# A change to a kernel

A Trainium2 kernel in raw Bass. Each change is traced through the code before it is run; then its result is given, and at the end why.

## The inputs

From the reference program:

~~~python
kernel_name = 'mk_gps_d1_gnn_r8_819f4f'
~~~

The reference program's inputs, by name, type and shape:

~~~text
x: float32 [6250, 256]
src: int32 [100000]
dst: int32 [100000]
L0_gnn_Wq: float32 [256, 256]
L0_gnn_Wk: float32 [256, 256]
L0_gnn_Wv: float32 [256, 256]
L0_gnn_Wo: float32 [256, 256]
L0_gnn_gamma: float32 [256]
L0_gnn_beta: float32 [256]
L0_mix_Wqkv: float32 [256, 768]
L0_mix_Wout: float32 [256, 256]
L0_mix_gamma: float32 [256]
L0_ffn_attention_mask: float32 [8, 1, 1, 512]
L0_ffn_wr: float32 [256, 1]
L0_ffn_br: float32 [1]
L0_ffn_w1: float32 [256, 1024]
L0_ffn_b1: float32 [1024]
L0_ffn_w2: float32 [1024, 256]
L0_ffn_b2: float32 [256]
~~~

## The kernel

This version passes the check below. Parts that the changes do not touch are left out, as marked.

~~~python
from contextlib import ExitStack
import numpy as np
import concourse.bass as bass
from concourse import mybir
F32 = mybir.dt.float32
BF16 = mybir.dt.bfloat16
I32 = mybir.dt.int32
ALU = mybir.AluOpType
ACT = mybir.ActivationFunctionType
AX = mybir.AxisListType.X
P = 128
N, D = 6250, 256
E = 100000
HEADS, DH = 8, 32
FF = 4 * D
NB = -(-N // P)
# ... lines 17 to 22 left out
TURNS = STEPS // GROUP
# ... lines 24 to 30 left out
AW = HEADS * HW
KVW = D + AW
SLOTS = 3 * GROUP
BANK = 512
# ... lines 35 to 43 left out
        self.eng, self.sem, self.base, self.n, self.turn, self.per = eng, sem, 0, 0, None, 0
# ... lines 45 to 47 left out
    def inc(self, ins):
        ins.then_inc(self.sem, 1)
        self.n += 1
    def wait(self):
        self.eng.wait_ge(self.sem, self.now())
    def link(self, ins):
        self.inc(ins)
        self.wait()
# ... lines 56 to 92 left out
def ds(start, size):
    return bass.ds(start, size)
def need(eng, sem, value):
    if not isinstance(value, int) or value > 0:
        eng.wait_ge(sem, value)
# ... lines 98 to 101 left out
def prepare_phase(nc, m, a):
# ... lines 103 to 126 left out
    CT = by_step(take(SROWS * CW))
    BNST = take(6 * NB).rearrange("p (b k) -> p b k", b=NB)
# ... lines 129 to 135 stand in the diff
    TOP, TOPT = take(D), take(2)
    DIAG = take(D).rearrange("p (k c) -> p k c", k=2)
    assert take.at <= m.arena.shape[1]
    last1 = lambda v: v.rearrange("p (r o) -> p r o", o=1)
    FULL = TILES - 1
# ... lines 141 to 146 left out
    TAIL = NB - 7
    XTT = m.arena[:, 33 * D:40 * D].rearrange("p (u k t) -> p u k t", u=7, k=2)
    xt = lambda b: XT[:, b % 2, :, :] if b < TAIL else XTT[:, b - TAIL, :, :]
    FIRST = m.arena[:, 0:GROUP * KVW].rearrange("p (s c) -> p s c", s=GROUP)
    assert GROUP * KVW <= 33 * D
    with ExitStack() as ctx:
        sem = lambda n: m.sem(n)
        three_sems = lambda n: [m.sem(f"{n}{u}") for u in range(3)]
        PX = ctx.enter_context(nc.psum_tensor("PX", [P, 2, 512], F32))
        PP = ctx.enter_context(nc.psum_tensor("PP", [P, 2, 6 * D], F32))
        w_in, e_in, rows_in, end_set, end_in = (sem(n) for n in ("w_in", "e_in", "rows_in", "end_set", "end_in"))
        wp_in = [sem(f"wp_in{g}") for g in range(3)]
# ... lines 159 to 162 left out
        tab_known, tab_turned, tab_made, tab_out = (sem(n) for n in ("tab_known", "tab_turned", "tab_made", "tab_out"))
        ends_known, ends_out, ends_back, chunk_known, chunk_out = (sem(n) for n in (
# ... lines 165 to 175 stand in the diff
        block = ctx.enter_context(nc.Block())
        real = lambda b: 0 <= b < NB
        first_row = 9
        @block.sync
        def _(sp):
# ... lines 181 to 191 left out
            ends = a.dst[0:FULL * P].rearrange("(t e) -> t e", e=P)[:, P - 1:P]
# ... lines 193 to 209 left out
            def tables(s):
# ... lines 211 to 223 left out
                if 0 <= s - 14 < SROWS:
                    r = s - 14
                    sp.wait_ge(ends_out, 32)
                    sp.dma_start(G[:, r, :], m.ends_d[1 + r * P:1 + (r + 1) * P, :]
                                 .rearrange("(o g x) k -> g o (x k)", o=1, x=GROUP)
                                 .broadcast_to([P // GROUP, GROUP, 3 * GROUP])).then_inc(ends_back, 16)
                    sp.dma_start(BEFORE[:, r, :], m.ends_d[r * P:(r + 1) * P, :]
                                 .rearrange("(o g x) k -> g o (x k)", o=1, x=GROUP)[:, :, 0:3]
                                 .broadcast_to([P // GROUP, GROUP, 3])).then_inc(ends_back, 16)
                if s == 22:
                    sp.wait_ge(tab_out, 16)
                    sp.dma_start(m.TAB[:, :], m.tab_d[:, :].rearrange("(k r) p -> k (r p)", k=TABS)).then_inc(tab_out, 16)
# ... lines 236 to 244 stand in the diff
            def store_query(b):
                sp.wait_ge(q_made, b + 1)
                sp.dma_start(m.qs_d[b * P:(b + 1) * P, :], QM[:, b % 3, :]).then_inc(qs_out[b % 3], 16)
            for s in range(NB + 3):
                if s % 4 == 1 and s // 4 + 4 < PARTS:
                    rows(s // 4 + 4)
                if real(s):
                    sp.wait_ge(xn_made, s + 1)
                    sp.dma_start(m.xn_d[s * P:(s + 1) * P, :], XN[:, s % 3, :]).then_inc(xn_out[s % 3], 16)
                b = s - 1
                if real(b):
                    u = b % 2
                    sp.wait_ge(kv_copied, b + 1)
                    if b == 0:
# ... lines 259 to 265 stand in the diff
                    u = b % 3
                    sp.wait_ge(xb_made, b + 1)
                    sp.dma_start(m.xb_d[b * P:(b + 1) * P, :], XB[:, u, :]).then_inc(xb_out[u], 16)
                    if b < TAIL:
                        store_query(b)
                tables(s)
# ... lines 272 to 278 stand in the diff
            sp.wait_ge(tab_out, 32)
            sp.wait_ge(rel_out, 16 * SROWS)
            sp.wait_ge(chunk_out, 16)
            for u in range(3):
                last = 16 * len(range(u, NB, 3))
                sp.wait_ge(xn_out[u], last)
                sp.wait_ge(xb_out[u], last)
                sp.wait_ge(qs_out[u], last)
            for u in range(2):
# ... lines 288 to 294 stand in the diff
            pool.wait_ge(pad_made, 1)
            nc.gpsimd.memset(PADI[0:1, :], NB * P).then_inc(pad_made, 1)
# ... lines 297 to 302 left out
            nc.gpsimd.memset(m.ident[:, :], 0.0).then_inc(made, 1)
# ... lines 304 to 313 left out
            nc.gpsimd.affine_select(out=m.ident[:, :], in_=m.ident[:, :], compare_op=ALU.not_equal, fill=1.0,
# ... lines 315 to 324 left out
            for r in range(SROWS):
                for k, (out, rows) in enumerate(((DINT, m.dst_rows), (SINT, m.src_rows))):
                    nc.gpsimd.indirect_dma_start(
# ... lines 328 to 334 stand in the diff
                base(b)
            pool.wait_ge(xb_made, NB)
            pool.wait_ge(rows_placed, SROWS)
            for u in range(2):
                pool.wait_ge(kv_out[u], 16 * len(range(u, NB, 2)))
            for j in range(GROUP):
                nc.gpsimd.indirect_dma_start(
                    out=FIRST[:, j, :], out_offset=None, in_=m.kv_d[:, :],
                    in_offset=bass.IndirectOffsetOnAxis(ap=m.SRC[:, j:j + 1], axis=0)).then_inc(first_in, 16)
            pool.wait_ge(first_in, 16 * GROUP)
        @block.scalar
        def _(act):
            full = lambda v: v.rearrange("(o c) -> o c", o=1).broadcast_to([P, D])
            mix = a.L0_mix_Wqkv.rearrange("(k p) n -> p k n", p=P)
            for n, (out, src) in enumerate((
                (m.WP[:, :, 0:256], a.L0_gnn_Wk.rearrange("(k p) n -> p k n", p=P)),
# ... lines 351 to 362 stand in the diff
                (m.rows[:, 4, :], a.L0_ffn_wr.rearrange("c o -> o c").broadcast_to([P, D])),
                (m.brc[:, :], a.L0_ffn_br.rearrange("(o c) -> o c", o=1).broadcast_to([P, 1])),
                (m.b1c[:, :], a.L0_ffn_b1.rearrange("(k p) -> p k", p=P)),
            )
            def load_behind(k):
                out, src = behind[k]
                act.dma_start(out, src, allow_slow_non_contiguous=True).then_inc(w_in, 16)
# ... lines 370 to 379 left out
            def turned_copy(b):
                act.wait_ge(turned, b + 1)
                if b < TAIL + 2:
                    need(act, done, b - 1)
                if b == TAIL:
                    act.wait_ge(xb_made, 40)
                nc.scalar.activation(xt(b), PX[:, b % 2, 0:D].rearrange("p (k t) -> p k t", k=2), ACT.Copy).then_inc(xt_made, 1)
            def copy_kv(b):
                u = b % 2
                act.wait_ge(kv_made, b + 1)
                if b >= 2:
                    act.wait_ge(kv_out[u], b // 2 * 16)
                nc.scalar.activation(KV[:, u, 0:D], PP[:, u, 0:D], ACT.Copy)
                nc.scalar.activation(KV[:, u, D:KVW].rearrange("p (h w) -> p h w", w=HW)[:, :, 0:DH],
                                     PP[:, u, D:2 * D].rearrange("p (h d) -> p h d", d=DH), ACT.Copy).then_inc(kv_copied, 1)
            def copy_mk(b):
                u = b % 2
                act.wait_ge(mk_made, b + 1)
                nc.scalar.activation(m.QA[:, b * AW + AW:b * AW + AW + D], PP[:, u, 2 * D:3 * D], ACT.Copy)
                need(act, maxed, b - 1)
# ... lines 400 to 411 stand in the diff
            for s in range(NB + 1):
                if real(s):
                    turned_copy(s)
# ... lines 415 to 450 stand in the diff
                    pe.wait_ge(counted, 1)
                    nc.tensor.matmul(PX[:, 0, D:D + NB], m.ones[:, :], CUT, start=True, stop=True).then_inc(counted, 1)
                if b == 3:
                    pe.wait_ge(tab_known, 1)
                    nc.tensor.transpose(PX[0:TABS * SROWS, 1, D:D + P], TABF.rearrange("p k r -> p (k r)"),
                                        m.ident[:, :]).then_inc(tab_turned, 1)
            for s in range(NB + 1):
                b = s
                if real(b):
# ... lines 460 to 468 left out
                    for k in range(2):
                        ins = nc.tensor.transpose(PX[:, u, k * P:(k + 1) * P], XN[:, b % 3, k * P:(k + 1) * P], m.ident[:, :])
                    r = b - first_row
                    if 0 <= r < SROWS:
                        n = min(P, STEPS - r * P)
                        pe.wait_ge(rel_known, 1)
                        for k, rows in enumerate((DROW, SROW)):
                            ins = nc.tensor.transpose(PX[:, u, D + k * P:D + k * P + n], rows[0:n, r, :], m.ident[0:n, 0:n])
# ... lines 477 to 488 left out
            for b in range(TAIL, NB):
                products(b, 2, done, q_sub)
                if b == TAIL + 2:
                    pe.wait_ge(maxed, NB)
                    for k in range(2):
                        ins = nc.tensor.transpose(PX[:, 0, k * P:(k + 1) * P], TOP[:, k * P:(k + 1) * P], m.ident[:, :])
                    ins.then_inc(top_turned, 1)
                if b == TAIL + 4:
                    pe.wait_ge(diag_made, 2)
                    for k in range(2):
                        ins = nc.tensor.matmul(PX[:, 1, k * P:(k + 1) * P], m.ones[:, :], DIAG[:, k, :], start=True, stop=True)
                    ins.then_inc(spread, 1)
        @block.vector
        def _(dve):
# ... lines 503 to 554 left out
            head = lambda x: x.rearrange("p (h d) -> p h d", h=HEADS)
# ... lines 556 to 563 left out
            def invert(g):
                dve.wait_ge(stat_std, g + 1)
                nc.vector.reciprocal(m.rstd[:, begin[g]:begin[g + 1]], m.rstd[:, begin[g]:begin[g + 1]]).then_inc(stat_made, 1)
            def normal(b):
# ... lines 568 to 572 left out
                nc.vector.tensor_scalar(XN[:, u, :], X[:, b, :], m.stat[:, b, 0:1], m.rstd[:, b:b + 1],
                                        ALU.subtract, ALU.mult).then_inc(xn_made, 1)
            def query(b):
# ... lines 576 to 578 left out
                t.link(nc.vector.tensor_reduce(QR[:, 1, :], head(QM[:, u, :]), AX, ALU.add))
                t.link(nc.vector.reciprocal(QR[:, 1, :], QR[:, 1, :]))
                nc.vector.scalar_tensor_tensor(out=head(QM[:, u, :]), in0=head(QM[:, u, :]), scalar=SCALE,
# ... lines 582 to 590 stand in the diff
                    dve.wait_ge(qs_out[b % 3], b // 3 * 16)
                nc.vector.tensor_tensor(head(QM[:, b % 3, :]), q, over(QR[:, 0, :]), ALU.subtract).then_inc(q_sub, 1)
            def key_tops(b):
                u = b % 2
                dve.wait_ge(mk_copied, b + 1)
                need(dve, maxed, b)
                n = NLAST if b == NB - 1 else P
                nc.vector.tensor_tensor(TOP[0:n, :], TOP[0:n, :], MK[0:n, u, :], ALU.max).then_inc(maxed, 1)
# ... lines 599 to 688 left out
            for b in range(TAIL, NB):
                tops(b)
                if b == TAIL + 3:
                    dve.wait_ge(top_turned, 1)
                    t.link(nc.vector.tensor_reduce(TOPT, PX[:, 0, 0:D].rearrange("p (k t) -> p k t", k=2), AX, ALU.max))
                    for k in range(2):
                        nc.vector.tensor_scalar(DIAG[:, k, :], m.ident[:, :], TOPT[:, k:k + 1], None, ALU.mult).then_inc(diag_made, 1)
# ... lines 696 to 700 left out
def edge_phase(nc, m, a):
    RING = m.arena[:, 0:SLOTS * KVW].rearrange("p (s c) -> p s c", s=SLOTS)
    take = Carver(m.arena, SLOTS * KVW)
    spare = Carver(m.WP.rearrange("p k n -> p (k n)"))
    OHT = take(2 * 8 * P).rearrange("p (h j e) -> p h j e", h=2, j=8)
# ... lines 706 to 708 left out
    RAW, YM, AWAY, AT = take(4), take(HEADS), take(1), take(8)
# ... lines 710 to 726 stand in the diff
        PQ = ctx.enter_context(nc.psum_tensor("PQ", [P, 2, 2 * BANK], F32))
# ... lines 728 to 734 stand in the diff
        chunk_in = [sem(f"e_chunk{u}") for u in range(3)]
        q_out, mulled, scored, v_mulled, hot = (sem(n) for n in ("e_q", "e_mulled", "e_scored", "e_vmulled", "e_hot"))
        sc_turned, ends_made, ends_spread, subbed, exped, ex_turned = (sem(n) for n in (
            "e_scturned", "e_ends", "e_spread", "e_sub", "e_exp", "e_exturned"))
# ... lines 739 to 745 stand in the diff
        hot_b, placed, spaced = sem("e_hotb"), sem("e_placed"), sem("e_spaced")
# ... lines 747 to 778 left out
        def _(sp):
            def load_rel(i, h):
                sp.dma_start(REL[:, h, :, :], m.rel_rows[ds(i * GROUP + 8 * h, 8), :].rearrange("(o s) e -> o s e", o=1)
                             .broadcast_to([P, 8, P])).then_inc(rel_in[h], 16)
            def load_chunk(i, u):
                sp.dma_start(CT[:, u, :], m.chunk_d[ds(i * GROUP, GROUP), 0:XA0].rearrange("(o j) w -> o j w", o=1)
                             .broadcast_to([HEADS, GROUP, XA0])).then_inc(chunk_in[u], 16)
            def load_pairs(i):
                sp.dma_start(XA, m.chunk_d[ds(i * GROUP, GROUP), XA0:XA0 + P].rearrange("(o j) w -> o j w", o=1)
# ... lines 788 to 795 stand in the diff
                    load_rel(i + 1, 0)
                if at_least(i, 1) and at_most(i, MIX - 1):
                    sp.wait_ge(k_sub, i)
# ... lines 799 to 805 left out
                if at_least(i, 1) and at_most(i, TURNS - 1):
# ... lines 807 to 814 stand in the diff
            load_pairs(0)
# ... lines 816 to 822 stand in the diff
            def turn(i, k, u):
# ... lines 824 to 834 left out
            nc.gpsimd.memset(SAME, 0.0).then_inc(same, 1)
            for g in range(P // DH):
                pool.wait_ge(same, g + 1)
                nc.gpsimd.memset(SAME[g * DH:(g + 1) * DH, g * DH:(g + 1) * DH], 1.0).then_inc(same, 1)
# ... lines 839 to 938 left out
        def _(pe):
            def expand(i, q, j, start):
# ... lines 941 to 943 left out
                ins = nc.tensor.matmul(PQ[:, q % 2, j * D:(j + 1) * D], OHT[:, q // 2, 4 * (q % 2) + j, :],
# ... lines 945 to 969 left out
            def slot(grow, sums, at, to, extra, then_grow=None, then_sums=None, fill=0):
# ... lines 971 to 975 left out
                for j in range(4):
                    if j in extra:
                        extra[j]()
# ... lines 979 to 988 left out
                        mark(*sums, j, to[j])
# ... lines 990 to 996 stand in the diff
            def spread_ends(c):
# ... lines 998 to 1000 left out
            def turn_weights(c):
                pe.wait_ge(exped, c + 1)
                nc.tensor.transpose(PS_EX, EXI[:, 0:P], m.ident[:, :])
            def turn_factor(c):
# ... lines 1005 to 1030 stand in the diff
                k_part, more = at_most(i, TURNS - 1), at_most(i, TURNS - 2)
                late, soft = at_least(i, 2), at_least(i, 1) and at_most(i, TURNS)
                mix = at_least(i, 1) and at_most(i, MIX)
                c = i - 1
                old, new = third(i, 2, GROUP * KVW), third(i, 1, GROUP * KVW)
                grow = [(i, 2), (i, 3)] if k_part else [None, None]
# ... lines 1037 to 1039 left out
                extra = [{}, {}, {}, {}]
                at = rows_of(i, 2) if k_part else None
                to = banks_of(i - 2, 1) if late else None
                if soft:
# ... lines 1044 to 1055 stand in the diff
                at, to = slot(grow[1], sums[1], at, to, extra[1], grow[2], sums[2], quiet)
                if ending:
                    pe.wait_ge(mulled, 4 * TURNS - (1 if k_part else 0))
                at, to = slot(grow[2], sums[2], at, to, extra[2], grow[3], sums[3], int(ending))
                slot(grow[3], sums[3], at, to, extra[3], fill=int(ending))
# ... lines 1061 to 1070 left out
        def _(dve):
# ... lines 1072 to 1076 left out
            def multiply(i, k, u, q):
# ... lines 1078 to 1080 left out
                nc.vector.tensor_tensor(keys, PQ[:, q % 2, :].rearrange("p (j c) -> p j c", j=4), keys, ALU.mult).then_inc(mulled, 1)
            def add_up(i, u, q):
                dve.wait_ge(mulled, i * 4 + (q + 1))
                if q == 0:
                    need(dve, sc_turned, i)
                nc.vector.tensor_reduce(SC.rearrange("p (h j) -> p j h", h=HEADS)[:, 4 * q:4 * q + 4, :],
                                        quad(u, q)[:, :, 0:D].rearrange("p j (h d) -> p j h d", d=DH), AX, ALU.add).then_inc(scored, 1)
            def weigh(c, u, q):
# ... lines 1089 to 1091 left out
                values = quad(u, q)[:, :, D:KVW].rearrange("p j (h w) -> p j h w", w=HW)
                nc.vector.tensor_tensor(values, values, PS_EX.rearrange("p (h j o) -> p j h o", h=HEADS, o=1)[:, 4 * q:4 * q + 4, :, :]
# ... lines 1094 to 1105 stand in the diff
                cut = CT[:, u, CUT0:CUT0 + P + 1]
                t.link(nc.vector.tensor_tensor_scan(TOP, cut[:, 0:P], PS_SC, -BIG, ALU.add, ALU.max))
                t.link(nc.vector.tensor_tensor_scan(TOP[:, ::-1], cut[:, 1:P + 1][:, ::-1], TOP[:, ::-1], -BIG, ALU.add, ALU.max))
                nc.vector.tensor_tensor(ENDS, m.diag[:, :].rearrange("p (o x) -> p o x", o=1).broadcast_to([P, 2, GROUP]),
                                        TOP[:, 0:P:P - 1].rearrange("p (e o) -> p e o", o=1).broadcast_to([P, 2, GROUP]),
                                        ALU.mult).then_inc(ends_made, 1)
            def whole_top(t, c, u):
# ... lines 1113 to 1115 left out
                t.link(nc.vector.tensor_tensor(SPREAD, CT[:, u, EQ0:EQ0 + 8 * GROUP].rearrange("p (k x) -> p k x", k=4),
                                               PS_END.rearrange("p (o x) -> p o x", o=1).broadcast_to([P, 4, 2 * GROUP]), ALU.add))
# ... lines 1118 to 1129 left out
            def keep_alpha(c):
                dve.wait_ge(exped, c + 1)
                need(dve, f_made, c)
                nc.vector.scalar_tensor_tensor(out=YM, in0=m.pick[:, 0, :], scalar=EXI[:, P:P + 1], in1=m.pick[:, 1, :],
                                               op0=ALU.mult, op1=ALU.add).then_inc(y_made, 1)
            def open_bank(c):
                return step_values(nc, m, mybir.EngineType.DVE, TAB_OPEN, c * GROUP, 1, 10)[0]
            def rescale(c, v):
# ... lines 1138 to 1141 left out
                live = PA[:, ds(bank(v % 4), AW)].rearrange("p (h w) -> p h w", w=HW)
                nc.vector.tensor_tensor(live, live, FACTOR.rearrange("p (h o) -> p h o", o=1).broadcast_to([P, HEADS, HW]),
# ... lines 1144 to 1160 stand in the diff
                for k in range(2):
                    t.inc(nc.vector.tensor_scalar(w[:, k, :], w[:, k, :], MEAN[:, k:k + 1], None, ALU.subtract))
                t.wait()
            def turn(i, k, u):
                k_part, more = at_most(i, TURNS - 1), at_most(i, TURNS - 2)
                late, soft = at_least(i, 2), at_least(i, 1) and at_most(i, TURNS)
                mix = at_least(i, 1) and at_most(i, MIX)
                ends = isinstance(i, int) and i == TURNS
                c, (kc, v), o = i - 1, before(k, u, 1), (u + 1) % 3
                if k_part:
                    multiply(i, k, u, 0)
                if ends:
# ... lines 1173 to 1175 left out
                if ends:
                    context_turned()
                if k_part:
                    multiply(i, k, u, 1)
# ... lines 1180 to 1185 stand in the diff
                if soft:
                    keep_alpha(c)
                    hots(c)
                    weigh(c, v, 0)
                    opened = open_bank(c)
                if k_part:
                    multiply(i, k, u, 3)
                if soft:
# ... lines 1194 to 1214 stand in the diff
            with dve.Fori(2, TURNS // 3 - 1) as k:
                t.enter(k - 2, 27)
                for u in range(3):
                    turn(k * 3 + u, k, u)
                t.leave(TURNS // 3 - 3)
# ... lines 1220 to 1226 stand in the diff
    X2 = m.arena[:, 0:NB * DW].rearrange("p (b c) -> p b c", c=DW)
    take = Carver(m.arena, 17000)
    ring = lambda k, n: take(k * n).rearrange("p (u c) -> p u c", u=k)
    QI, NI, XB, BASE = (ring(4, D) for _ in range(4))
    AI, YG, YX = (ring(3, D) for _ in range(3))
    ATQ = ring(3, 2 * D)
# ... lines 1233 to 1236 left out
    AHEAD = 3
    EARLY = 6
    f = SearchTables(m)
    with ExitStack() as ctx:
        sem = lambda n: m.sem(n)
        four = lambda n: [m.sem(f"{n}{u}") for u in range(4)]
        PT = ctx.enter_context(nc.psum_tensor("POT", [P, 3, 512], F32))
        PO = ctx.enter_context(nc.psum_tensor("POO", [P, 4, 512], F32))
# ... lines 1245 to 1247 left out
        squared, rooted, inverted, scaled, summed, x1_made, spread = (sem(n) for n in (
# ... lines 1249 to 1313 left out
        def _(act):
# ... lines 1315 to 1325 left out
            def roots(t):
                lo, hi = (1 if t >= AHEAD else 2), (4 if t < NB else 2)
# ... lines 1328 to 1355 left out
        def _(pe):
            def turn(b):
# ... lines 1358 to 1362 left out
                for k in range(2):
                    ins = nc.tensor.transpose(PT[:, b % 3, k * P:(k + 1) * P], AI[:, b % 3, k * P:(k + 1) * P], m.ident[:, :])
                ins.then_inc(turned, 1)
            def mix(b):
# ... lines 1367 to 1373 left out
                for k in range(2):
                    ins = nc.tensor.matmul(PO[:, b % 4, D:2 * D], ATQ[:, b % 3, D + k * P:D + (k + 1) * P], m.Wmix[:, k, :],
# ... lines 1376 to 1383 left out
        def _(dve):
            t = Tally(dve, chain)
            def invert(c):
                lo, hi = (1 if c >= AHEAD else 2), (4 if c < NB else 2)
# ... lines 1388 to 1435 left out
def feed_forward_phase(nc, m, a):
    KT = -(-KEEP // P)
# ... lines 1438 to 1442 left out
    UP = 8
    f = SearchTables(m)
    take, spot = Carver(m.arena), Carver(m.arena, 17000)
    HOT = take(NB * P // 2, BF16).rearrange("p (b q) -> p b q", b=NB)
    PLACE = take(NB * KT // 2 + 1, BF16)[:, 0:NB * KT].rearrange("p (b t) -> p b t", b=NB)
    LIST = take(NB * KT, BF16).rearrange("p (b k t) -> p b k t", b=NB, k=2)
    XG = take(UP * DW).rearrange("p (b c) -> p b c", b=UP)
# ... lines 1450 to 1452 left out
    SIGN, BITS, TOP, LOW, RANKI, SLOTI, QI = (take(NB, I32) for _ in range(7))
# ... lines 1454 to 1461 left out
    HT = spot(8 * 512).rearrange("p (c t) -> p c t", c=8)
    XT = spot(2 * 512).rearrange("p (k t) -> p k t", k=2)
    with ExitStack() as ctx:
        sem = lambda n: m.sem(n)
        PH = ctx.enter_context(nc.psum_tensor("PFH", [P, 4, 512], F32))
        PY = ctx.enter_context(nc.psum_tensor("PFY", [P, 2, 512], F32))
        PX = ctx.enter_context(nc.psum_tensor("PFX", [P, 2, 512], F32))
        PS, PL = PX[:, 0, :], PX[:, 1, :]
        w_in, chain, counted, total, ties, tied = (sem(n) for n in ("f_win", "f_chain", "f_cnt", "f_tot", "f_ties", "f_tied"))
        placed, part_listed, hot, listed, token_made = (sem(n) for n in ("f_placed", "f_part", "f_hot", "f_listed", "f_token"))
        x_turned, x_copied, table_in = (sem(n) for n in ("f_xturned", "f_xcopied", "f_table"))
        h_made, h_act, y_made, y_taken, done, passed = (sem(n) for n in (
# ... lines 1474 to 1535 left out
        def _(pe):
# ... lines 1537 to 1543 left out
            for b in range(NB):
                if b % 7 == 0:
                    pe.wait_ge(hot, b // 7 + 1)
                ins = nc.tensor.matmul(PL[:, 0:2 * KT], HOT[:, b, :], LIST[:, b, :, :].rearrange("p k t -> p (k t)"),
                                       start=(b == 0), stop=(b == NB - 1))
            ins.then_inc(listed, 1)
            def turn(g):
                for j, t in enumerate(g):
                    pe.wait_ge(x_in[t % UP], (t // UP + 1) * 16)
                    for k in range(2):
                        ins = nc.tensor.transpose(PX[:, k, j * P:(j + 1) * P], XG[:, t % UP, k * P:(k + 1) * P], m.ident[:, :])
                ins.then_inc(x_turned, 1)
            def hidden(i, g):
                pe.wait_ge(x_copied, i * 2 + 2)
                for c in range(8):
                    need(pe, h_act, i * 8 + c - 3)
                    for k in range(2):
                        ins = nc.tensor.matmul(PH[:, c % 4, 0:width(g)], W1[:, k, c * P:(c + 1) * P], XT[:, k, 0:width(g)],
                                               start=(k == 0), stop=(k == 1))
                    ins.then_inc(h_made, 1)
            def out(i, g):
                pe.wait_ge(h_act, i * 8 + 8)
                for j, t in enumerate(g):
                    need(pe, y_taken, t - 1)
                    for c in range(8):
                        ins = nc.tensor.matmul(PY[0:rows(t), t % 2, 0:D], HT[:, c, j * P:j * P + rows(t)], W2[:, c, :],
# ... lines 1570 to 1580 left out
        def _(dve):
# ... lines 1582 to 1645 left out
            def finish(k):
# ... lines 1647 to 1655 left out
                nc.vector.scalar_tensor_tensor(out=RES[0:n, u, :], in0=TMP[0:n, u, :], scalar=WT[0:n, k:k + 1],
                                               in1=BG[0:n, u, :], op0=ALU.mult, op1=ALU.add).then_inc(done, 1)
            for k in range(KT):
                finish(k)
def build_program(nc, a):
    m = Mem()
    with ExitStack() as ctx:
        sb = lambda n, shape, dt=F32: ctx.enter_context(nc.sbuf_tensor(n, shape, dt))
        m.QA = sb("block_rows", [P, (NB + 1) * AW])
        m.arena = sb("arena", [P, SLOTS * KVW + 5280])
        m.WP = sb("w_project", [P, 2, 6 * D])
        m.Wo, m.Wout, m.Wmix = sb("w_o", [P, 2, D]), sb("w_out", [P, 2, D]), sb("w_mix", [P, 2, D])
# ... lines 1668 to 1670 left out
        m.ident, m.ones, m.upper = sb("ident", [P, P]), sb("ones", [P, P]), sb("upper", [P, P])
# ... lines 1672 to 1677 left out
        dram = lambda n, shape, dt=F32: nc.dram_tensor(n, shape, dt, kind="Internal").ap()
        m.dst_rows, m.src_rows = dram("dst_rows", [TILES, P], I32), dram("src_rows", [TILES, P], I32)
        m.rel_rows = dram("rel_rows", [STEPS, P], BF16)
# ... lines 1681 to 1688 stand in the diff
            m.sem = lambda name: used.append(nc.alloc_semaphore(name)) or used[-1]
# ... lines 1690 to 1708 left out
~~~

## The check

Each version is built for the chip and then run in the instruction-level simulator with its race detector on. The run must end, and the outputs must be finite and agree with the reference within bounds. A version can fail by a data race, a semaphore race, a deadlock, NaN or inf, wrong values, a read of memory that it has not written, or a refusal by the build. The simulator fills memory that was never written with NaN and refuses most reads of bytes that still belong to an earlier tile.

## Change 1, to the kernel above

~~~diff
--- before.py
+++ after.py
@@ -129,7 +129,7 @@
     pair = lambda n: take(2 * n).rearrange("p (u c) -> p u c", u=2)
     XN = take(3 * D).rearrange("p (u c) -> p u c", u=3)
     three = lambda n: take(3 * n).rearrange("p (u c) -> p u c", u=3)
-    MK, MV, KV = (pair(n) for n in (D, D, KVW))
+    MK, KV = (pair(n) for n in (D, KVW))
     QM, XB = three(D), three(D)
     XT = pair(D).rearrange("p u (k t) -> p u k t", k=2)
     QR = take(2 * HEADS).rearrange("p (s h) -> p s h", s=2)
@@ -165,11 +165,11 @@
             "ends_known", "ends_out", "ends_back", "chunk_known", "chunk_out"))
         pad_made, x_zeroed, rows_placed = sem("pad_made"), sem("x_zeroed"), sem("rows_placed")
         xn_made, turned, xt_made, done = (sem(n) for n in ("p_xn", "p_turned", "p_xt", "p_done"))
-        mv_copied, kv_copied, mk_copied, maxed = (sem(n) for n in ("p_mv", "p_kv", "p_mk", "p_max"))
+        kv_copied, mk_copied, maxed = (sem(n) for n in ("p_kv", "p_mk", "p_max"))
         q_sub, q_exp, q_made = (sem(n) for n in ("p_qsub", "p_qexp", "p_qmade"))
         xn_out = [sem(f"p_xno{u}") for u in range(3)]
-        kv_out, mk_out, mv_out = ([m.sem(f"{n}{u}") for u in range(2)] for n in ("p_kvo", "p_mko", "p_mvo"))
-        kv_made, mk_made, mv_made, first_in = (sem(n) for n in ("p_kvm", "p_mkm", "p_mvm", "p_first"))
+        kv_out, mk_out = ([m.sem(f"{n}{u}") for u in range(2)] for n in ("p_kvo", "p_mko"))
+        kv_made, mk_made, first_in = (sem(n) for n in ("p_kvm", "p_mkm", "p_first"))
         xb_out, qs_out = (three_sems(n) for n in ("p_xbo", "p_qso"))
         xb_made, ones_set = sem("p_xb"), sem("p_ones")
         top_turned, diag_made, spread = (sem(n) for n in ("p_topt", "p_diag", "p_spread"))
@@ -236,9 +236,6 @@
                 if s == 28:
                     sp.wait_ge(chunk_known, 1)
                     sp.dma_start(m.chunk_d[:, :].rearrange("(r p) w -> p r w", p=P), CT).then_inc(chunk_out, 16)
-            def store_value(b):
-                sp.wait_ge(mv_copied, b + 1)
-                sp.dma_start(m.mv_d[b * P:(b + 1) * P, :], MV[:, b % 2, :]).then_inc(mv_out[b % 2], 16)
             def store_key(b):
                 sp.wait_ge(mk_copied, b + 1)
                 sp.dma_start(m.mk_d[b * P:(b + 1) * P, :], MK[:, b % 2, :]).then_inc(mk_out[b % 2], 16)
@@ -259,7 +256,6 @@
                         sp.wait_ge(ones_set, 1)
                     sp.dma_start(m.kv_d[b * P:(b + 1) * P, :], KV[:, u, :]).then_inc(kv_out[u], 16)
                     if b < TAIL:
-                        store_value(b)
                         store_key(b)
                 b = s - 3
                 if real(b):
@@ -272,7 +268,6 @@
             for b in range(TAIL, NB):
                 store_key(b)
             for b in range(TAIL, NB):
-                store_value(b)
                 if b > TAIL:
                     store_query(b - 1)
             store_query(NB - 1)
@@ -288,7 +283,6 @@
                 last = 16 * len(range(u, NB, 2))
                 sp.wait_ge(kv_out[u], last)
                 sp.wait_ge(mk_out[u], last)
-                sp.wait_ge(mv_out[u], last)
         @block.gpsimd
         def _(pool):
             nc.gpsimd.memset(PADI[0:2, :], 0).then_inc(pad_made, 1)
@@ -328,7 +322,7 @@
                         out=out[:, r, :], out_offset=None, in_=rows[:, :],
                         in_offset=bass.IndirectOffsetOnAxis(ap=TI[:, r:r + 1], axis=0)).then_inc(rows_in, 16)
                 if r == 1:
-                    pool.wait_ge(w_in, 16 * 9)
+                    pool.wait_ge(w_in, 16 * 10)
                 if 1 <= r <= 3:
                     base(r - 1)
             for b in range(3, NB):
@@ -351,12 +345,12 @@
                 (m.WP[:, :, 256:512], a.L0_gnn_Wv.rearrange("(k p) n -> p k n", p=P)),
                 (m.WP[:, :, 512:768], a.L0_gnn_Wq.rearrange("(k p) n -> p k n", p=P)),
                 (m.WP[:, :, 768:1024], mix[:, :, D:2 * D]),
-                (m.WP[:, :, 1024:1280], mix[:, :, 2 * D:3 * D]),
-                (m.WP[:, :, 1280:1536], mix[:, :, 0:D]),
+                (m.WP[:, :, 1024:1280], mix[:, :, 0:D]),
             )):
                 act.dma_start(out, src, allow_slow_non_contiguous=True).then_inc(wp_in[n // 2], 16)
             behind = (
                 (m.Wo[:, :, :], a.L0_gnn_Wo.rearrange("(k p) n -> p k n", p=P)),
+                (m.Wmix[:, :, :], mix[:, :, 2 * D:3 * D]),
                 (m.Wout[:, :, :], a.L0_mix_Wout.rearrange("(k p) n -> p k n", p=P)),
                 (m.rows[:, 0, :], full(a.L0_gnn_gamma)), (m.rows[:, 1, :], full(a.L0_gnn_beta)),
                 (m.rows[:, 2, :], full(a.L0_mix_gamma)), (m.rows[:, 3, :], full(a.L0_ffn_b2)),
@@ -400,12 +394,6 @@
                 if b >= 2:
                     act.wait_ge(mk_out[u], b // 2 * 16)
                 nc.scalar.activation(MK[:, u, :], PP[:, u, 3 * D:4 * D], ACT.Copy).then_inc(mk_copied, 1)
-            def copy_mv(b):
-                u = b % 2
-                act.wait_ge(done, b + 1)
-                if b >= 2:
-                    act.wait_ge(mv_out[u], b // 2 * 16)
-                nc.scalar.activation(MV[:, u, :], PP[:, u, 4 * D:5 * D], ACT.Copy).then_inc(mv_copied, 1)
             def exps(b):
                 act.wait_ge(q_sub, b + 1)
                 nc.scalar.activation(QM[:, b % 3, :], QM[:, b % 3, :], ACT.Exp).then_inc(q_exp, 1)
@@ -415,36 +403,33 @@
                 roots_at(s)
                 b = s - 1
                 if 0 <= b < TAIL:
-                    copy_mv(b)
                     copy_kv(b)
                     copy_mk(b)
                 elif real(b):
                     copy_kv(b)
                 for k in range(3 * s, 3 * s + 3):
-                    if k < 9:
+                    if k < 10:
                         load_behind(k)
                 if 0 <= s - 2 < TAIL:
                     exps(s - 2)
             for b in range(TAIL, NB):
                 copy_mk(b)
             for b in range(TAIL, NB):
-                copy_mv(b)
                 if b > TAIL:
                     exps(b - 1)
             exps(NB - 1)
-            act.wait_ge(w_in, 16 * 9)
+            act.wait_ge(w_in, 16 * 10)
         @block.tensor
         def _(pe):
             pe.wait_ge(made, 12)
             def products(b, g, made_here, taken):
                 need(pe, taken, b - 1)
-                if g == 2:
-                    need(pe, mv_copied, b - 1)
+                lo, hi = g * 512, min((g + 1) * 512, 5 * D)
                 if b == 0:
-                    pe.wait_ge(wp_in[g], 16 * 2)
+                    pe.wait_ge(wp_in[g], 16 * (hi - lo) // D)
                 for k in range(2):
-                    ins = nc.tensor.matmul(PP[:, b % 2, g * 512:(g + 1) * 512], xt(b)[:, k, :],
-                                           m.WP[:, k, g * 512:(g + 1) * 512], start=(k == 0), stop=(k == 1))
+                    ins = nc.tensor.matmul(PP[:, b % 2, lo:hi], xt(b)[:, k, :],
+                                           m.WP[:, k, lo:hi], start=(k == 0), stop=(k == 1))
                 ins.then_inc(made_here, 1)
             def early(b):
                 if b == 0:
@@ -582,9 +567,8 @@
                                                in1=over(QR[:, 1, :]), op0=ALU.mult, op1=ALU.mult).then_inc(q_made, 1)
             def tops(b):
                 u = b % 2
-                q = head(PP[:, u, 5 * D:6 * D])
+                q = head(PP[:, u, 4 * D:5 * D])
                 dve.wait_ge(done, b + 1)
-                dve.wait_ge(mv_copied, b + 1)
                 need(dve, q_sub, b)
                 t.link(nc.vector.tensor_reduce(QR[:, 0, :], q, AX, ALU.max))
                 if b >= 3:
@@ -710,17 +694,19 @@
     assert take.at <= m.arena.shape[1]
     CT = spare(3 * XA0).rearrange("p (u w) -> p u w", u=3)
     XA = spare(P)
-    MK, KX = spare(D), spare(D)
+    KEYS = spare(2 * D)
+    MK, KX = KEYS[:, 0:D], KEYS[:, D:2 * D]
     SAME, RDEN, MEAN = spare(P), spare(2), spare(2)
-    MV = spare(2 * P + 2).rearrange("p (k w) -> p k w", k=2)
-    SUM = spare(2 * P + 2).rearrange("p (k w) -> p k w", k=2)
+    XN = spare(D + 1)
+    SUM = spare(2 * D + 2).rearrange("p (k w) -> p k w", k=2)
     SC, TOP, EXI = spare(P), spare(P), spare(P + 1)
     FACTOR = spare(HEADS)
     ENDS = spare(2 * GROUP).rearrange("p (e x) -> p e x", e=2)
     SPREAD = spare(4 * 2 * GROUP).rearrange("p (k x) -> p k x", k=4)
     TOPS = spare(12).rearrange("p (u k) -> p u k", u=3)
     assert spare.at <= 12 * D
-    CTX, CTXT = (v.rearrange("p (k c) -> p k c", k=2) for v in (KX, MK))
+    TURNED = KEYS.rearrange("p (j w) -> p j w", j=2)
+    CTXT = XN[:, 0:D].rearrange("p (k c) -> p k c", k=2)
     MIX = NB
     with ExitStack() as ctx:
         sem = lambda n: m.sem(n)
@@ -728,7 +714,7 @@
         PA = ctx.enter_context(nc.psum_tensor("PACC", [P, 3 * BANK], F32))
         PS = ctx.enter_context(nc.psum_tensor("PSM", [P, BANK], F32))
         PS_SC, PS_F, PS_END = PS[:, 0:P], PS[:, P:P + HEADS], PS[:, 136:136 + 2 * GROUP]
-        PS_EX, PS_CTX = PS_SC, PS[:, 168:168 + 2 * P + 2]
+        PS_EX, PS_CTX = PS_SC, PS[:, 168:168 + D + 1]
         rel_in = [sem(f"e_rel{h}") for h in range(2)]
         hot_t = [sem(f"e_hott{h}") for h in range(2)]
         kv_in = [sem(f"e_kv{k}") for k in range(3 * QUADS)]
@@ -739,7 +725,8 @@
         y_made, f_made, f_copied, rescaled = (sem(n) for n in (
             "e_y", "e_f", "e_fcopied", "e_rescaled"))
         stepped, shut, zeroed, chain = (sem(n) for n in ("e_stepped", "e_shut", "e_zeroed", "e_chain"))
-        mk_in, mv_in, k_sub, k_exp, ctx_out, summed = (sem(n) for n in ("e_mk", "e_mv", "e_ksub", "e_kexp", "e_ctx", "e_summed"))
+        mk_in, xn_in, k_sub, k_exp, ctx_out, summed = (sem(n) for n in ("e_mk", "e_xn", "e_ksub", "e_kexp", "e_ctx", "e_summed"))
+        copied, values_made = sem("e_copied"), sem("e_values")
         same, chain_c, ctx_made, ctx_turned, ctxt_made, m_made = (sem(n) for n in (
             "e_same", "e_chainc", "e_cm", "e_ct", "e_ctt", "e_m"))
         passed, apart, pairs_in = sem("e_passed"), sem("e_apart"), sem("e_pairs")
@@ -788,8 +775,8 @@
                              .broadcast_to([HEADS, GROUP, P])).then_inc(pairs_in, 16)
             def load_key(i):
                 sp.dma_start(MK, m.mk_d[ds(i * P, P), :]).then_inc(mk_in, 16)
-            def load_value(i):
-                sp.dma_start(MV[:, :, 0:P], m.mv_d[ds(i * P, P), :].rearrange("p (k c) -> p k c", k=2)).then_inc(mv_in, 16)
+            def load_normal(i):
+                sp.dma_start(XN[:, 0:D], m.xn_d[ds(i * P, P), :]).then_inc(xn_in, 16)
             def turn(i, k, u):
                 if at_most(i, TURNS - 2):
                     sp.wait_ge(apart, i * 4 + 2)
@@ -807,8 +794,8 @@
                     sp.wait_ge(rescaled, i)
                     load_pairs(i)
                 if at_least(i, 1) and at_most(i, MIX - 1):
-                    sp.wait_ge(summed, i)
-                    load_value(i)
+                    sp.wait_ge(summed, i * 2)
+                    load_normal(i)
             for h in range(2):
                 load_rel(0, h)
             load_chunk(0, 0)
@@ -816,7 +803,7 @@
             load_chunk(1, 1)
             load_chunk(2, 2)
             load_key(0)
-            load_value(0)
+            load_normal(0)
             turns(sp, turn)
         @block.gpsimd
         def _(pool):
@@ -990,7 +977,7 @@
                 return following
             def turn_scores(c):
                 pe.wait_ge(scored, c * 4 + 4)
-                need(pe, summed, min(c, MIX) if isinstance(c, int) else c)
+                need(pe, summed, 2 * min(c, MIX) if isinstance(c, int) else c * 2)
                 need(pe, v_mulled, c * 4)
                 need(pe, rescaled, c)
                 nc.tensor.transpose(PS_SC, SC, m.ident[:, :]).then_inc(sc_turned, 1)
@@ -1005,26 +992,35 @@
                 pe.wait_ge(pairs_in, c * 16 + 16)
                 pe.wait_ge(y_made, c + 1)
                 nc.tensor.matmul(PS_F, XA, YM, start=True, stop=True).then_inc(f_made, 1)
-            def context(i):
+            def context(i, k):
                 n = NLAST if isinstance(i, int) and i == MIX - 1 else P
-                pe.wait_ge(k_exp, i + 1)
-                pe.wait_ge(mv_in, i * 16 + 16)
-                pe.wait_ge(v_mulled, i * 4 + 4)
-                pe.wait_ge(rescaled, i + 1)
-                for k in range(2):
-                    ins = nc.tensor.matmul(PS_CTX[:, k * (P + 1):(k + 1) * (P + 1)], KX[0:n, k * P:(k + 1) * P], MV[0:n, k, :],
-                                           start=True, stop=True)
-                ins.then_inc(ctx_out, 1)
+                if k == 0:
+                    pe.wait_ge(k_exp, i + 1)
+                    pe.wait_ge(xn_in, i * 16 + 16)
+                    pe.wait_ge(v_mulled, i * 4 + 4)
+                    pe.wait_ge(rescaled, i + 1)
+                else:
+                    pe.wait_ge(summed, i * 2 + 1)
+                nc.tensor.matmul(PS_CTX, KX[0:n, k * P:(k + 1) * P], XN[0:n, :], start=True, stop=True).then_inc(ctx_out, 1)
             def turn_context():
                 pe.wait_ge(mulled, 4 * TURNS)
                 pe.wait_ge(ctx_made, 2)
                 for k in range(2):
-                    ins = nc.tensor.transpose(PQ[:, 1, k * P:(k + 1) * P], CTX[:, k, :], m.ident[:, :])
+                    for j in range(2):
+                        ins = nc.tensor.transpose(PQ[:, 1, j * D + k * P:j * D + (k + 1) * P], SUM[:, k, j * P:(j + 1) * P],
+                                                  m.ident[:, :])
                 ins.then_inc(ctx_turned, 1)
+            def context_values():
+                pe.wait_ge(copied, 1)
+                for k in range(2):
+                    for j in range(2):
+                        ins = nc.tensor.matmul(PQ[:, 1, 2 * D + k * P:2 * D + (k + 1) * P], m.Wmix[:, j, k * P:(k + 1) * P],
+                                               TURNED[:, j, k * P:(k + 1) * P], start=(j == 0), stop=(j == 1))
+                ins.then_inc(values_made, 1)
             def mix_weights():
                 pe.wait_ge(ctxt_made, 1)
                 for k in range(2):
-                    ins = nc.tensor.matmul(PQ[:, 1, 2 * D + k * D:2 * D + (k + 1) * D], CTXT[:, k, :], m.Wout[:, k, :],
+                    ins = nc.tensor.matmul(PQ[:, 1, k * D:(k + 1) * D], CTXT[:, k, :], m.Wout[:, k, :],
                                            start=True, stop=True)
                 ins.then_inc(m_made, 1)
             def turn(i):
@@ -1044,12 +1040,14 @@
                     extra[0][2] = lambda: spread_ends(c)
                     extra[2][0] = lambda: (turn_weights(c), turn_factor(c))
                 if mix:
-                    extra[3][2] = lambda: context(c)
+                    extra[3][2] = lambda: context(c, 0)
+                    extra[3][3] = lambda: context(c, 1)
                 if soft:
                     extra[0][0] = lambda: turn_scores(c)
                 if isinstance(i, int) and i == TURNS:
                     extra[0][1] = turn_context
-                    extra[1][1] = mix_weights
+                    extra[0][3] = context_values
+                    extra[1][3] = mix_weights
                 ending = isinstance(i, int) and i >= TURNS - 1
                 quiet = int(ending and not k_part)
                 at, to = slot(grow[0], sums[0], at, to, extra[0], grow[1], sums[1], quiet)
@@ -1094,12 +1092,12 @@
                                         .broadcast_to([P, 4, HEADS, HW]), ALU.mult).then_inc(v_mulled, 1)
             def context_key(i):
                 dve.wait_ge(mk_in, i * 16 + 16)
-                need(dve, ctx_out, i)
+                need(dve, ctx_out, i * 2)
                 nc.vector.tensor_tensor(KX, MK, m.TOPB[:, :], ALU.subtract).then_inc(k_sub, 1)
-            def context_sum(i):
-                dve.wait_ge(ctx_out, i + 1)
-                need(dve, summed, i)
-                nc.vector.tensor_tensor(SUM, SUM, PS_CTX.rearrange("p (k w) -> p k w", k=2), ALU.add).then_inc(summed, 1)
+            def context_sum(i, k):
+                dve.wait_ge(ctx_out, i * 2 + (k + 1))
+                need(dve, summed, i * 2 + (k - 1))
+                nc.vector.tensor_tensor(SUM[:, k, :], SUM[:, k, :], PS_CTX, ALU.add).then_inc(summed, 1)
             def local_top(t, c, k, u):
                 dve.wait_ge(sc_turned, c + 1)
                 dve.wait_ge(chunk_in[u], k * 16 + 16)
@@ -1144,17 +1142,20 @@
                                         ALU.mult).then_inc(rescaled, 1)
             t = Tally(dve, chain)
             def context_done():
-                dve.wait_ge(summed, MIX)
+                dve.wait_ge(summed, 2 * MIX)
                 for k in range(2):
-                    t.inc(nc.vector.reciprocal(RDEN[:, k:k + 1], SUM[:, k, P:P + 1]))
+                    t.inc(nc.vector.reciprocal(RDEN[:, k:k + 1], SUM[:, k, D:D + 1]))
                 t.wait()
-                dve.wait_ge(same, P // DH + 1)
                 for k in range(2):
-                    nc.vector.scalar_tensor_tensor(out=CTX[:, k, :], in0=SUM[:, k, 0:P], scalar=RDEN[:, k:k + 1], in1=SAME,
-                                                   op0=ALU.mult, op1=ALU.mult).then_inc(ctx_made, 1)
+                    nc.vector.tensor_scalar(SUM[:, k, 0:D], SUM[:, k, 0:D], RDEN[:, k:k + 1], None, ALU.mult).then_inc(ctx_made, 1)
             def context_turned():
                 dve.wait_ge(ctx_turned, 1)
-                nc.vector.tensor_copy(CTXT, PQ[:, 1, 0:D].rearrange("p (k t) -> p k t", k=2)).then_inc(ctxt_made, 1)
+                nc.vector.tensor_copy(TURNED, PQ[:, 1, 0:2 * D].rearrange("p (j w) -> p j w", j=2)).then_inc(copied, 1)
+            def context_heads():
+                dve.wait_ge(values_made, 1)
+                dve.wait_ge(same, P // DH + 1)
+                nc.vector.tensor_tensor(CTXT, PQ[:, 1, 2 * D:3 * D].rearrange("p (k c) -> p k c", k=2),
+                                        SAME.rearrange("p (o c) -> p o c", o=1).broadcast_to([P, 2, P]), ALU.mult).then_inc(ctxt_made, 1)
             def centre(w):
                 t.link(nc.vector.tensor_reduce(MEAN, w[:, :, :], AX, ALU.add))
                 t.link(nc.vector.tensor_scalar(MEAN, MEAN, 1.0 / D, None, ALU.mult))
@@ -1180,6 +1181,8 @@
                     add_up(i, u, 0)
                 if soft:
                     whole_top(t, c, v)
+                if ends:
+                    context_heads()
                 if k_part:
                     multiply(i, k, u, 2)
                     add_up(i, u, 1)
@@ -1194,21 +1197,23 @@
                     weigh(c, v, 1)
                     rescale(c, opened)
                     weigh(c, v, 2)
-                if k_part:
-                    add_up(i, u, 3)
                 if soft:
                     weigh(c, v, 3)
                 if k_part:
+                    add_up(i, u, 3)
+                if mix:
+                    context_sum(c, 0)
+                if k_part:
                     add_up(i, u, 2)
                 if mix:
-                    context_sum(c)
+                    context_sum(c, 1)
                 if at_most(i, MIX - 1):
                     context_key(i)
             nc.vector.memset(ZERO, 0.0).then_inc(zeroed, 1)
             nc.vector.tensor_scalar(AWAY, m.iota_col[:, 0:1], -1.0, None, ALU.mult).then_inc(zeroed, 1)
             t.inc(nc.vector.memset(TOPS, 0.0))
             t.inc(nc.vector.memset(SUM, 0.0))
-            t.link(nc.vector.memset(MV[:, :, P], 1.0))
+            t.link(nc.vector.memset(XN[:, D:D + 1], 1.0))
             centre(m.Wo)
             for i in range(6):
                 turn(i, i // 3, i % 3)
@@ -1220,7 +1225,7 @@
             for i in range((TURNS // 3 - 1) * 3, TURNS + 2):
                 turn(i, i // 3, i % 3)
             dve.wait_ge(m_made, 1)
-            t.link(nc.vector.tensor_copy(m.Wmix[:, :, :], PQ[:, 1, 2 * D:4 * D].rearrange("p (k c) -> p k c", k=2)))
+            t.link(nc.vector.tensor_copy(m.Wmix[:, :, :], PQ[:, 1, 0:2 * D].rearrange("p (k c) -> p k c", k=2)))
             centre(m.Wmix)
             dve.wait_ge(stepped, STEPS)
 def output_phase(nc, m, a):
@@ -1681,8 +1686,8 @@
         m.ends_d, m.chunk_d = dram("row_ends", [SALL + 1, 3]), dram("chunk_tables", [SALL, CW])
         m.tab_d = dram("step_tables_d", [TABS * SROWS, P], I32)
         m.kv_d = dram("kv_rows", [NB * P, KVW])
-        m.mk_d, m.mv_d, m.xn_d, m.xb_d, m.qs_d = (dram(n, [NB * P, D]) for n in (
-            "mix_k_rows", "mix_v_rows", "xn_rows", "xb_rows", "mix_q_rows"))
+        m.mk_d, m.xn_d, m.xb_d, m.qs_d = (dram(n, [NB * P, D]) for n in (
+            "mix_k_rows", "xn_rows", "xb_rows", "mix_q_rows"))
         m.xn2_d = dram("xn2_rows", [NB * P, DW])
         for phase in (prepare_phase, edge_phase, output_phase, feed_forward_phase):
             used = []
~~~

### Trace

1. Hunks in order.
- Prepare: MV pair removed from the arena. Semaphores p_mv, p_mvo and p_mvm go, with store_value, copy_mv and their waits.
- w_in total goes from 9 to 10 DMAs. A new load fills m.Wmix from `mix[:, :, 2 * D:3 * D]`. WP shrinks to 5 pieces, with the query at 1024:1280.
- products uses lo/hi; tops reads PP 4D:5D.
- Edge: KEYS (MK and KX joined), XN [P, D+1], SUM [P, 2, D+1], TURNED over KEYS, CTXT over XN, PS_CTX 257 wide. xn_in, copied and values_made are new.
- load_normal replaces load_value. context and context_sum are split in halves, and summed and ctx_out count by 2.
- turn_context makes four transposes, context_values is new, and mix_weights moves to PQ[:, 1, 0:512]. context_heads applies SAME.
- DVE order changes: weigh 3 comes before add_up 3. The final copy comes from PQ[:, 1, 0:2D]. mv_d is removed.

2. w_in. `behind` now holds Wo, Wmix, Wout, rows 0 to 3, rows 4, brc and b1c: 10 entries. The loop `range(3 * s, 3 * s + 3)` with `k < 10` issues k=0..8 at s=0..2 and k=9 at s=3. Total 160, as both printed waits ask.

3. Can Pool's wait for 160 form a cycle, now that the last load sits in ACT step 3? Before it, ACT runs turned_copy(3), copy_kv(2) and copy_mk(2).
- copy_kv(2) needs `kv_out[0]` 16, stored by SP at s=1. copy_mk(2) needs mk_out[0] 16, also from s=1, and maxed 1.
- turned 4 needs XN block 3, whose slot 0 was stored at s=0.
- SP first waits on xb_made at its own s=3, after storing kv block 2, so it blocks nothing that ACT step 3 needs.
- The printed branches of `tables` start at s=14. The printed lines show no path from base(0) back to ACT step 3.

4. wp_in. n//2 over five loads gives 2, 2, 1. The wait `16 * (hi - lo) // D` is 32, 32 and, for g=2 (1024..1280), 16*256//256 = 16. Each wait meets its total. The query product lands in PP 4D:5D, where tops reads. No printed reader of WP 1280:1536 remains in this phase.

5. Removed waits. mv_copied kept ACT's read and DVE's read of bank 2 apart, and kept PE from overwriting it. ACT now never reads bank 2; DVE waits `done, b + 1`, and PE waits q_sub b-1 before rewriting the slot of b-2. KV sits in bank 0 and MK in bank 1, each with its own counter. So the bank has one reader, still guarded both ways.

6. Tail. SP stores all keys, then queries b-1. ACT does copy_mk, then exps(b-1) after q_sub. DVE tops(b) needs qs_out of b-3, whose store comes earlier in SP's order. No wait names a removed semaphore in printed lines.

7. Space in WP: 3072 columns. PS_EX as "p (h j)" with 8 heads over 128 columns gives GROUP=16. Without CT: 128+512+128+4+257+514+256+129+8+32+128+12 = 2108. That leaves 964, so XA0 may be at most 321. XA0 must hold CUT (129) and EQ (128), 257 in all if nothing else is there; 771+2108 = 2879 would fit. XA0's definition is left out, so this stays open with 64 columns of slack over the visible contents.

8. PS_CTX covers 168..424, 257 fp32, inside one 512-column bank. The matmul has moving width 257, and lhsT is KX[0:n, 128 columns]. For the last block NLAST = 6250-6144 = 106 rows on both operands. Legal.

9. Who writes XN? Columns 0:D come from the DMA of m.xn_d, stored in prepare and waited in full through xn_out. Column D comes from `memset(XN[:, D:D + 1], 1.0)`, linked on DVE before its turns. PE's context(0,0) waits v_mulled 4 and rescaled 1, both later DVE events. Every byte is written first.

10. Counters, turn i=1 (c=0). DVE passes weigh(0,3), so v_mulled=4. PE context(0,0) runs and ctx_out=1. context_sum(0,0) waits 1 and makes summed 1. PE context(0,1) waits summed 1, overwrites PS_CTX, ctx_out=2. context_sum(0,1) waits 2 and makes summed 2. context_key(1) needs ctx_out 2, SP load_normal(1) needs summed 2.
Middle, c=20: sum(20,0) waits ctx_out 41 and summed 39, exactly after the prior (19,0); sum(20,1) waits 42 and 40.
Last, c=48: 97 and 98; context_done waits 98.

11. Does PE blocking in context(c,1) stop DVE? Between weigh(c,3) and context_sum(c,0), DVE only does add_up(i,3), which waits mulled of its own multiply. Between the two sums it does add_up(i,2). Neither needs a later PE instruction. scored still gains 4 per turn, and turn_scores waits for all four.

12. Could PE write bank PS beside a reader? Context(c,0) waits v_mulled and rescaled, past the DVE reads of PS_EX and the factor. Context(c,1) follows a finished sum, and DVE then touches only SC and the ring. turn_scores(c) waits `2 * min(c, MIX)`, or `c * 2` in the loop: at turn i+1 that is 2i, sum(i-1,1) included. The conditional covers the whole product, so the integer branch caps at 98. The bank has no overlap.

13. t.enter(k - 2, 27): the split sums use summed, not the Tally, so the count per trip does not move.

14. The turn i=TURNS. PE slot 0: turn_scores, turn_context, spread_ends, context_values; slot 1 j=3: mix_weights. DVE: context_done and local_top appear to stand in left-out lines, then context_turned, whole_top, context_heads. spread_ends wants ends_made from local_top; context_values wants `copied`, signalled before whole_top; context_heads wants values_made, already reachable; mix_weights then wants ctxt_made. Slot 1's sums concern the earlier turn. The wait chain runs forward only.

15. Aliases. TURNED overwrites MK and KX after summed 98, which implies ctx_out 98 and the finished key reads. CTXT overwrites XN after the same point. In PQ[:, 1], transposes fill bank 0:512; the values go to 512:768, and each k group closes before the next start. mix_weights rewrites 0:512 only after ctxt_made, later than the DVE copy out. Whether the `fill` work avoids this half is left out. The wait for 4*TURNS-1 before it in turn TURNS-1 leaves only q=3, in half 1, live, which fits fills in half 0.

16. Algebra. SUM[k] = K_k^T·XN, divided by the ones column. Transposes give TURNED[x, j, key of k]. `m.Wmix[:, j, k-part]`^T @ TURNED summed over j gives [value, key], the transposed context. SAME is symmetric, so masking there is equal. CTXT^T @ Wout gives [key, out] as before. xt is made from the XN that is stored, so this Wmix is the value projection.

17. Operands. context_sum has one PSUM input, and context_heads has PSUM plus SBUF broadcast. context_done's tensor_scalar is in place with the same pattern. RDEN is waited by t.wait. m.Wmix is read by PE before values_made, which DVE passes before overwriting it. Whether a left-out line uses m.Wmix as scratch cannot be seen.

18. Weighing. No printed fault was met. Residual risks are the WP assert and hidden users of Wmix. The riskiest access is the second context matmul overwriting PS_CTX, closed by `pe.wait_ge(summed, i * 2 + 1)`. The forecast is a pass.

Verdict before the run: it passes the check (chance of passing: 85 in 100).

### Result

The version passed the check. It also gave the right result on a Trainium2 chip.

## Why change 1 passed

A near version deadlocked:

~~~text
DeadlockException: Deadlock detected!
simulate(): machine quiescent with 15 timeline(s) still parked — deadlock:
  Core 0: PE waits for DVE, DVE waits for PE.
  The program has branches, so an instruction said to be still to come may never run.
  Core 0: PE is stuck at I-15312 (Matmult, kernel.py:1023): e_ctt (Sem150) is 0 and must be >= 1. DVE I-17089 (TensorTensor, kernel.py:1157) would add 1, but comes 4 instructions after I-17082, where DVE is stuck.
  Core 0: DVE is stuck at I-17082 (EventSemaphore, just before kernel.py:1091): e_f (Sem131) is 51 and must be >= 52. PE I-15341 (Matmult, kernel.py:994) would add 1, but comes 10 instructions after I-15312, where PE is stuck.
[cut]
~~~

From that version to this one:

~~~diff
--- before.py
+++ after.py
@@ -1182,4 +1182,6 @@
                 if soft:
                     whole_top(t, c, v)
+                if ends:
+                    context_heads()
                 if k_part:
                     multiply(i, k, u, 2)
@@ -1192,6 +1194,4 @@
                 if k_part:
                     multiply(i, k, u, 3)
-                if ends:
-                    context_heads()
                 if soft:
                     weigh(c, v, 1)
~~~

The tightest place is the turn `i == TURNS`, after the last context sum, where PE and DVE hand work back and forth in program order. PE runs `mix_weights` at `extra[1][3]`. Only afterwards, at `extra[2][0]`, does it run `turn_factor(c)`, which adds to `f_made`. `mix_weights` waits `ctxt_made`, which `context_heads` adds on DVE. DVE must therefore reach `context_heads` before anything that needs this turn's `f_made`. Here it stands right after `whole_top(t, c, v)`, ahead of `weigh(c, v, 0)`. Its wait for `values_made` is met from `extra[0][3]`, which needs `copied`, signalled earlier by `context_turned`.

The near version put `context_heads` after `multiply(i, k, u, 3)`, so after `weigh(c, v, 0)`. Its run shows the cycle. PE I-15312 waits for `e_ctt`, still 0. DVE I-17089 would add it but sits 4 instructions after I-17082, where DVE waits for `e_f` to reach 52. PE I-15341 would add that, 10 instructions after I-15312. That wait is likely the one that opens `weigh`, whose first lines are left out.

The deciding rule comes from code and message: each engine's waits block its later instructions, so crossed waits never clear.

The trace in hindsight. The forecast was right. Step 14 decided it: it walked the turn `i == TURNS` through `copied`, `values_made` and `ctxt_made` and found the chain forward. It stopped short of the real risk, since it never set `weigh(c, v, 0)` or `f_made` against `mix_weights`, and step 18 named the `PS_CTX` overwrite as riskiest instead. Steps 3, 7, 14, 15 and 17 leaned on left-out lines: table steps, `XA0`, the place of `context_done` and `local_top`, `fill`, and hidden uses of `m.Wmix`. The pass settles that the `spare.at` assert holds and that none of these breaks the simulated run; the separate chip run also gave the right result.

To carry over. When a change threads a new PE and DVE exchange through an existing turn, list each engine's waits in issue order and check that the DVE step PE waits for precedes every DVE wait that only a later PE instruction satisfies, including waits of neighbouring unchanged calls.
